# Order of the sync engine's loads and waits in the first pass: scatter indices, gather indices, keep rows and x1 stores

A Trainium2 kernel in raw Bass, reviewed for correctness before it was run.

## The reference

~~~python
import numpy as np
import jax
import jax.numpy as jnp
def _softmax(x, axis=-1):
    return jax.nn.softmax(x, axis=axis)
def _gelu(x):
    return jax.nn.gelu(x, approximate=True)
def _silu(x):
    return jax.nn.silu(x)
def _sigmoid(x):
    return jax.nn.sigmoid(x)
def _layernorm(x, axis=-1, eps=1e-05):
    m = jnp.mean(x, axis=axis, keepdims=True)
    v = jnp.var(x, axis=axis, keepdims=True)
    return (x - m) / jnp.sqrt(v + eps)
def _scatter_add(tgt, idx, src, axis=0):
    return tgt.at[idx].add(src)
def _segment_sum(src, seg, n):
    return jax.ops.segment_sum(src, seg, n)
kernel_name = 'mk_gnn_preln_d2_gnn_r64_a2e471'
def setup_inputs(seed: int=0):
    np.random.seed(seed)
    _w = jnp.asarray
    def _rec_inputs():
        import jax
        import jax.numpy as jnp
        _gk = jax.random.key(seed)
        x = -0.0003713 + 1 * jax.random.normal(jax.random.fold_in(_gk, 1), (100000, 128), jnp.float32)
        src = jax.random.randint(jax.random.fold_in(_gk, 2), (50000,), 0, 100000, jnp.int32)
        dst = jax.random.randint(jax.random.fold_in(_gk, 3), (50000,), 0, 100000, jnp.int32)
        _o = jnp.argsort(dst, stable=True)
        src = src[_o]
        dst = dst[_o]
        edge_attr_20 = jax.random.uniform(jax.random.fold_in(_gk, 12), (50000, 20), jnp.float32, 0.0, 1)
        edge_weight = jax.random.uniform(jax.random.fold_in(_gk, 13), (50000,), jnp.float32, 0.0, 0.999998)
        return (x, src, dst, edge_attr_20, edge_weight)
    x, src, dst, edge_attr_20, edge_weight = _rec_inputs()
    def _L0_gnn_setup():
        import jax, jax.numpy as jnp
        import numpy as np
        N_NODES = 100000
        N_EDGES = 25000
        IN_DIM = 128
        HEADS = 4
        OUT_C = 32
        NEG_SLOPE = 0.2
        key = jax.random.key(seed)
        ks = jax.random.split(key, 8)
        x = jax.random.normal(ks[0], (N_NODES, IN_DIM), dtype=jnp.float32)
        s = float(np.sqrt(2.0 / (IN_DIM + HEADS * OUT_C)))
        W_l = jax.random.normal(ks[1], (IN_DIM, HEADS * OUT_C), dtype=jnp.float32) * s
        b_l = jnp.zeros((HEADS * OUT_C,), dtype=jnp.float32)
        W_r = jax.random.normal(ks[2], (IN_DIM, HEADS * OUT_C), dtype=jnp.float32) * s
        b_r = jnp.zeros((HEADS * OUT_C,), dtype=jnp.float32)
        att = jax.random.normal(ks[3], (HEADS, OUT_C), dtype=jnp.float32) * float(np.sqrt(2.0 / (HEADS + OUT_C)))
        bias = jnp.zeros((HEADS * OUT_C,), dtype=jnp.float32)
        src = jax.random.randint(ks[4], (N_EDGES,), 0, N_NODES, dtype=jnp.int64)
        dst = jax.random.randint(ks[5], (N_EDGES,), 0, N_NODES, dtype=jnp.int64)
        dst = jnp.where(dst == src, (dst + 1) % N_NODES, dst)
        return {'x': x, 'W_l': W_l, 'b_l': b_l, 'W_r': W_r, 'b_r': b_r, 'att': att, 'bias': bias, 'src': src, 'dst': dst}
    _L0_gnn_all = _L0_gnn_setup()
    _L0_gnn_in = {k: v for k, v in _L0_gnn_all.items() if k in ('W_l', 'b_l', 'W_r', 'b_r', 'att', 'bias')}
    del _L0_gnn_all
    def _L1_gnn_setup():
        import jax, jax.numpy as jnp
        import numpy as np
        LOG2 = float(np.log(2.0))
        def shifted_softplus(x):
            return jax.nn.softplus(x) - LOG2
        key = jax.random.key(seed)
        ks = jax.random.split(key, 12)
        n_atoms, n_edges = (20000, 10000)
        n_atom_basis, n_rbf, n_filters = (128, 20, 128)
        s = lambda fan_in: 1.0 / np.sqrt(fan_in)
        return {'x': jax.random.normal(ks[0], (n_atoms, n_atom_basis), jnp.float32), 'f_ij': jax.random.uniform(ks[1], (n_edges, n_rbf), jnp.float32), 'rcut_ij': jax.random.uniform(ks[2], (n_edges,), jnp.float32), 'idx_i': jnp.sort(jax.random.randint(ks[3], (n_edges,), 0, n_atoms)), 'idx_j': jax.random.randint(ks[4], (n_edges,), 0, n_atoms), 'W_in2f': jax.random.normal(ks[5], (n_atom_basis, n_filters), jnp.float32) * s(n_atom_basis), 'Wf1': jax.random.normal(ks[6], (n_rbf, n_filters), jnp.float32) * s(n_rbf), 'bf1': jnp.zeros((n_filters,), jnp.float32), 'Wf2': jax.random.normal(ks[7], (n_filters, n_filters), jnp.float32) * s(n_filters), 'bf2': jnp.zeros((n_filters,), jnp.float32), 'Wo1': jax.random.normal(ks[8], (n_filters, n_atom_basis), jnp.float32) * s(n_filters), 'bo1': jnp.zeros((n_atom_basis,), jnp.float32), 'Wo2': jax.random.normal(ks[9], (n_atom_basis, n_atom_basis), jnp.float32) * s(n_atom_basis), 'bo2': jnp.zeros((n_atom_basis,), jnp.float32)}
    _L1_gnn_all = _L1_gnn_setup()
    _L1_gnn_in = {k: v for k, v in _L1_gnn_all.items() if k in ('W_in2f', 'Wf1', 'bf1', 'Wf2', 'bf2', 'Wo1', 'bo1', 'Wo2', 'bo2')}
    del _L1_gnn_all
    return {'x': x, 'src': src, 'dst': dst, 'edge_attr_20': edge_attr_20, 'edge_weight': edge_weight, 'L0_gnn_W_l': _L0_gnn_in['W_l'], 'L0_gnn_b_l': _L0_gnn_in['b_l'], 'L0_gnn_W_r': _L0_gnn_in['W_r'], 'L0_gnn_b_r': _L0_gnn_in['b_r'], 'L0_gnn_att': _L0_gnn_in['att'], 'L0_gnn_bias': _L0_gnn_in['bias'], 'L1_gnn_W_in2f': _L1_gnn_in['W_in2f'], 'L1_gnn_Wf1': _L1_gnn_in['Wf1'], 'L1_gnn_bf1': _L1_gnn_in['bf1'], 'L1_gnn_Wf2': _L1_gnn_in['Wf2'], 'L1_gnn_bf2': _L1_gnn_in['bf2'], 'L1_gnn_Wo1': _L1_gnn_in['Wo1'], 'L1_gnn_bo1': _L1_gnn_in['bo1'], 'L1_gnn_Wo2': _L1_gnn_in['Wo2'], 'L1_gnn_bo2': _L1_gnn_in['bo2']}
def reference(x, src, dst, edge_attr_20, edge_weight, L0_gnn_W_l, L0_gnn_b_l, L0_gnn_W_r, L0_gnn_b_r, L0_gnn_att, L0_gnn_bias, L1_gnn_W_in2f, L1_gnn_Wf1, L1_gnn_bf1, L1_gnn_Wf2, L1_gnn_bf2, L1_gnn_Wo1, L1_gnn_bo1, L1_gnn_Wo2, L1_gnn_bo2):
    import jax
    import jax.numpy as jnp
    def _L0_gnn_ref(x, W_l, b_l, W_r, b_r, att, bias, src, dst):
        import jax, jax.numpy as jnp
        import numpy as np
        N_NODES = 100000
        N_EDGES = 25000
        IN_DIM = 128
        HEADS = 4
        OUT_C = 32
        NEG_SLOPE = 0.2
        N = x.shape[0]
        H, C = att.shape
        x_l = (x @ W_l + b_l).reshape(N, H, C)
        x_r = (x @ W_r + b_r).reshape(N, H, C)
        loop = jnp.arange(N, dtype=src.dtype)
        s = jnp.concatenate([src, loop])
        d = jnp.concatenate([dst, loop])
        m = x_l[s] + x_r[d]
        m = jnp.where(m >= 0, m, NEG_SLOPE * m)
        e = jnp.einsum('ehc,hc->eh', m, att)
        seg_max = jax.ops.segment_max(e, d, num_segments=N)
        e = jnp.exp(e - seg_max[d])
        denom = jax.ops.segment_sum(e, d, num_segments=N)
        alpha = e / denom[d]
        out = jax.ops.segment_sum(alpha[:, :, None] * x_l[s], d, num_segments=N)
        return out.reshape(N, H * C) + bias
    def _L1_gnn_ref(x, f_ij, rcut_ij, idx_i, idx_j, W_in2f, Wf1, bf1, Wf2, bf2, Wo1, bo1, Wo2, bo2):
        import jax, jax.numpy as jnp
        import numpy as np
        LOG2 = float(np.log(2.0))
        def shifted_softplus(x):
            return jax.nn.softplus(x) - LOG2
        n_atoms = x.shape[0]
        h = x @ W_in2f
        Wij = shifted_softplus(f_ij @ Wf1 + bf1) @ Wf2 + bf2
        Wij = Wij * rcut_ij[:, None]
        msg = h[idx_j] * Wij
        agg = jax.ops.segment_sum(msg, idx_i, num_segments=n_atoms)
        out = shifted_softplus(agg @ Wo1 + bo1) @ Wo2 + bo2
        return out
    h = jnp.maximum(_layernorm(x, axis=-1), 0.0)
    x = x + _L0_gnn_ref(h, L0_gnn_W_l, L0_gnn_b_l, L0_gnn_W_r, L0_gnn_b_r, L0_gnn_att, L0_gnn_bias, src, dst)
    h = jnp.maximum(_layernorm(x, axis=-1), 0.0)
    x = x + _L1_gnn_ref(h, edge_attr_20, edge_weight, src, dst, L1_gnn_W_in2f, L1_gnn_Wf1, L1_gnn_bf1, L1_gnn_Wf2, L1_gnn_bf2, L1_gnn_Wo1, L1_gnn_bo1, L1_gnn_Wo2, L1_gnn_bo2)
    return x
_drawn_inputs = setup_inputs
def setup_inputs(seed=0):
    import zlib
    import numpy as np
    out = dict(_drawn_inputs(seed))
    spreads = {'L0_gnn_b_l': (0.0, 0.1),
     'L0_gnn_b_r': (0.0, 0.8),
     'L0_gnn_bias': (0.0, 0.1),
     'L1_gnn_bf1': (0.0, 0.8),
     'L1_gnn_bf2': (0.0, 0.62),
     'L1_gnn_bo1': (0.0, 0.1),
     'L1_gnn_bo2': (0.0, 0.1)}
    factors = {'edge_attr_20': 3.116, 'edge_weight': 2.974}
    for name, (base, spread) in spreads.items():
        noise = np.random.default_rng([zlib.crc32(name.encode()), seed]).standard_normal(out[name].shape)
        drawn = base * np.exp(spread * noise) if base else spread * noise
        out[name] = jnp.asarray(drawn.astype(out[name].dtype))
    for name, factor in factors.items():
        out[name] = (out[name] * factor).astype(out[name].dtype)
    return out
~~~

## The kernel before

This version passed the check below.

Parts that the change does not touch are left out, as marked.

~~~python
from contextlib import ExitStack
import concourse.bass as bass
from concourse import mybir
P = 128
F = 128
HEADS = 4
HC = F // HEADS
TILES = 4
C = TILES * P
J = 16
GROUP = J * P
QUADS = J // 4
J_ACT = J - 2
DST_ACT = 0
RX = 4
RN = 2
EPS = 1e-5
SLOPE = 0.2
SKIP = 1 << 20
EARLY = (1, 1)
ALU = mybir.AluOpType
ACT = mybir.ActivationFunctionType
F32 = mybir.dt.float32
BF16 = mybir.dt.bfloat16
I32 = mybir.dt.int32
def turn(k, u):
    return k + u // 2 + 1
def gnn(nc, x, src, dst, edge_attr, edge_weight, W_l, b_l, W_r, b_r, att, bias,
        W_in, Wf1, bf1, Wf2, bf2, Wo1, bo1, Wo2, bo2, out):
    N = x.shape[0]
    E = src.shape[0]
    RBF = edge_attr.shape[1]
    NC = -(-E // C)
    NC += NC % 2
    NG = -(-N // GROUP)
    FULL = E // C
    REST = E - FULL * C
    assert NG == NC // 2
    assert REST and NC == FULL + 1 and NC <= P and NC >= 6 and NG >= 4
    x1_dram = nc.dram_tensor("x1_dram", (N, F), F32).ap()
    x1_end_dram = nc.dram_tensor("x1_end_dram", (NC, P, TILES * F), F32).ap()
    sum_dram = nc.dram_tensor("sum_dram", (N + C, F), F32).ap()
    goes_dram = nc.dram_tensor("goes_dram", (NC, C), BF16).ap()
    src_dram = nc.dram_tensor("src_dram", (NC, C), F32).ap()
    keep_dram = nc.dram_tensor("keep_dram", (NC, C), BF16).ap()
    weight_dram = nc.dram_tensor("weight_dram", (NC, C), F32).ap()
    attr_dram = nc.dram_tensor("attr_dram", (NC * C, RBF), F32).ap()
    with ExitStack() as ctx:
        def sb(name, shape, dt=F32):
            return ctx.enter_context(nc.sbuf_tensor(name, shape, dt))
        def two(name, shape, dt=F32):
            return [sb(f"{name}{i}", shape, dt) for i in range(2)]
        def sem(name):
            return ctx.enter_context(nc.semaphore(name))
        def sems(name, n=2):
            return [sem(f"{name}{i}") for i in range(n)]
        bank = [ctx.enter_context(nc.psum_tensor(f"bank{i}", [P, 512], F32)) for i in range(8)]
# ... lines 58 to 75 left out
        ones3 = sb("ones3", [3, 512], BF16)
        index = sb("index", [P, 12 * NC], I32)
        columns = sb("columns", [P, 8 * NC])
        dump = sb("dump", [P, TILES])
# ... lines 80 to 89 left out
        with ExitStack() as place:
            def at(name, shape, dt=F32):
                return place.enter_context(nc.sbuf_tensor(name, shape, dt))
# ... lines 93 to 165 left out
                     "sq2": sb(f"{name}_sq2{i}", [P, n]),
                     "var": sb(f"{name}_var{i}", [P, n]),
                     "log": sb(f"{name}_log{i}", [P, n]),
                     "rstd": sb(f"{name}_rstd{i}", [P, n]),
                     "shift": sb(f"{name}_shift{i}", [P, n])}
                    for i in range(rings)]
        stat_d = stat("stat_d", J, 2)
        stat_e = stat("stat_e", 2 * TILES, 2)
        gidx = [sb(f"gidx{i}", [P, 8], I32) for i in range(2)]
        sidx = [sb(f"sidx{i}", [P, 4], I32) for i in range(2)]
        load_const = sem("load_const"); pool_setup = sem("pool_setup")
        load_raw = sem("load_raw"); load_weight = sem("load_weight")
        pool_step = sem("pool_step"); sync_step = sem("sync_step")
        setup = sem("setup")
        weights_ready = sem("weights_ready")
        keep_ready = sem("keep_ready"); index_turned = sem("index_turned")
        index_ready = sem("index_ready"); store_setup = sem("store_setup"); parts = sem("parts")
        xd_loaded = sems("xd_loaded", RX); x1_stored = sems("x1_stored", RN)
        d_six = sem("d_six"); d_sumdif = sem("d_sumdif"); d_sq = sem("d_sq"); d_var = sem("d_var")
        d_log = sem("d_log"); d_rstd = sem("d_rstd"); d_shift = sem("d_shift")
        d_norm_act = sem("d_norm_act"); d_norm_dve = sem("d_norm_dve")
        d_turned = sem("d_turned"); d_relu = sem("d_relu"); d_mm = sem("d_mm"); d_x1_ready = sem("d_x1_ready")
        gidx_loaded = sems("gidx_loaded"); keep_loaded = sems("keep_loaded")
        src_gathered = sems("src_gathered"); dst_gathered = sems("dst_gathered")
        cleared = sem("cleared"); early_scattered = sems("early_scattered"); end_stored = sems("end_stored")
        six = sem("six"); sumdif = sem("sumdif"); sq = sem("sq"); var = sem("var")
        log_var = sem("log_var"); rstd = sem("rstd"); shift = sem("shift")
        norm_src = sem("norm_src"); norm_dst = sem("norm_dst")
        turned_src = sem("turned_src"); turned_dst = sem("turned_dst")
        h_dst = sem("h_dst")
        self_mm = sem("self_mm"); v_mm = sem("v_mm"); edge_mm = sem("edge_mm"); base_mm = sem("base_mm")
        self_relu = sem("self_relu"); v_copied = sem("v_copied"); edge_relu = sem("edge_relu")
        score_mm = sem("score_mm"); max_carry = sem("max_carry"); max_scan = sem("max_scan")
        dif_decay = sem("dif_decay"); dif_score = sem("dif_score")
        exp_decay = sem("exp_decay"); exp_score = sem("exp_score"); exp_self = sem("exp_self")
        decay = sem("decay"); weighted = sem("weighted"); den_scan = sem("den_scan"); sum_scan = sem("sum_scan")
        den_all = sem("den_all"); den_log = sem("den_log"); den_rec = sem("den_rec")
        base_ready = sem("base_ready"); att_out = sem("att_out"); out_turned = sem("out_turned")
        x1_ready = sem("x1_ready"); early_ready = sem("early_ready")
        b_x_ld = sems("b_x_ld"); b_fa_ld = sems("b_fa_ld"); b_goes_ld = sems("b_goes_ld"); b_w_ld = sems("b_w_ld")
        b_src_ld = sems("b_src_ld"); sidx_ld = sems("sidx_ld"); b_col_ld = sems("b_col_ld")
        x1_scattered = sems("x1_scattered"); added = sems("added")
        ones_set = sem("ones_set"); b_six = sem("b_six"); b_sumdif = sem("b_sumdif"); b_sq = sem("b_sq")
        b_var = sem("b_var"); b_logv = sem("b_logv"); b_rstd = sem("b_rstd"); b_shift = sem("b_shift")
        b_norm = sem("b_norm"); b_xo_ready = sem("b_xo_ready")
        b_fa_turned = sem("b_fa_turned"); b_f_ready = sem("b_f_ready"); b_z1 = sem("b_z1")
        b_abs_done = sem("b_abs_done"); b_exp_done = sem("b_exp_done"); b_ln_done = sem("b_ln_done")
        b_s1_ready = sem("b_s1_ready"); b_turned = sem("b_turned"); b_h_ready = sem("b_h_ready")
        b_hf = sem("b_hf"); b_filter = sem("b_filter"); b_neg_ready = sem("b_neg_ready")
        b_fill_ready = sem("b_fill_ready"); b_t_ready = sem("b_t_ready"); b_msg_ready = sem("b_msg_ready")
        b_msg_turned = sem("b_msg_turned"); b_part1 = sem("b_part1"); b_rest1 = sem("b_rest1"); b_part2 = sem("b_part2"); b_part3 = sem("b_part3"); b_same_ready = sem("b_same_ready")
        b_before_ready = sem("b_before_ready"); b_count = sem("b_count"); b_dup_ready = sem("b_dup_ready")
        b_at_ready = sem("b_at_ready"); b_summed = sem("b_summed"); b_sum_ready = sem("b_sum_ready")
        f_x1_ld = sems("f_x1_ld", RX); f_sum_ld = sems("f_sum_ld", RX); out_stored = sems("out_stored", RN)
        f_turned = sem("f_turned"); f_abs = sem("f_abs")
        f_exp = sem("f_exp"); f_ln = sem("f_ln"); f_s = sem("f_s"); f_y = sem("f_y"); f_out = sem("f_out")
        N_CONST = 17
        N_RAW = 9
        in_slot = [len(range(i, NG, RN)) for i in range(RN)]
        HALF = NC // 2
        bound = N - 1
        ROUNDS = (NG - 1 - RX) // RX
        def early(s):
            return EARLY[s] * F
        def late(s):
            return 16 * (TILES - EARLY[1 - s])
        def node_rows(a, g):
            start = g * GROUP if not isinstance(g, int) or g < NG - 1 else N - GROUP
            return a[bass.ds(start, GROUP), :].rearrange("(p j) f -> p (j f)", p=P)
        block = ctx.enter_context(nc.Block())
        @block.sync
        def _(sp):
            def const(tile, a):
                sp.dma_start(tile, a).then_inc(load_const, 16)
            for tile, a in ((wl, W_l), (wr, W_r), (win, W_in), (wf2, Wf2), (wo1, Wo1), (wo2, Wo2)):
                const(tile[:, :], a)
            const(wf1[0:RBF, :], Wf1)
            const(wf1[RBF:RBF + 1, :], bf1.rearrange("(a f) -> a f", a=1))
            const(cols[:, 0:1], att.rearrange("h (c o) -> (h c) o", o=1))
            for n, a in enumerate((b_l, b_r)):
                const(cols[:, 1 + n:2 + n], a.rearrange("(f o) -> f o", o=1))
            for n, a in enumerate((bf2, bo1)):
                const(cols[:, 4 + n:5 + n], a.rearrange("(f o) -> f o", o=1))
            for n, a in enumerate((b_l, bias, bo2)):
                const(rows3[:, n * F:(n + 1) * F], a.rearrange("(a f) -> a f", a=1).broadcast_to([3, F]))
            const(bo2_all[:, :], bo2.rearrange("(a f) -> a f", a=1).broadcast_to([P, F]))
            sp.wait_ge(pool_setup, 1)
            def by_chunk(i, r0, r1, a):
                sp.dma_start(raw[r0:r1, i, :], a.rearrange("(r c) -> r c", c=C)).then_inc(load_raw, 16)
            def part(i, r, c0, a):
                sp.dma_start(raw[r:r + 1, i, c0:c0 + a.shape[0]], a.rearrange("(o c) -> o c", o=1)).then_inc(load_raw, 16)
            by_chunk(0, 0, FULL, src[0:FULL * C])
            part(0, FULL, 0, src[FULL * C:E])
            by_chunk(1, 0, FULL, dst[0:FULL * C])
            part(1, FULL, 0, dst[FULL * C:E])
            by_chunk(2, 0, FULL, dst[1:FULL * C + 1])
            part(2, FULL, 0, dst[FULL * C + 1:E])
            part(3, 0, 1, dst[0:C - 1])
            by_chunk(3, 1, FULL, dst[C - 1:FULL * C - 1])
            part(3, FULL, 0, dst[FULL * C - 1:E - 1])
            sp.dma_start(weight_f[0:FULL, :], edge_weight[0:FULL * C].rearrange("(r c) -> r c", c=C)).then_inc(load_weight, 16)
            sp.dma_start(weight_f[FULL:NC, 0:REST], edge_weight[FULL * C:E].rearrange("(r c) -> r c", r=1)).then_inc(load_weight, 16)
            for g in range(RX):
                sp.dma_start(d_x[g][:, :], node_rows(x, g)).then_inc(xd_loaded[g], 16)
            sp.wait_ge(pool_setup, 2)
            flat = attr_dram.rearrange("e r -> (e r)")
            sp.dma_start(flat[0:E * RBF].rearrange("(a b) -> a b", a=400),
                         edge_attr.rearrange("e r -> (e r)").rearrange("(a b) -> a b", a=400)).then_inc(store_setup, 16)
            pad_rows = (NC * C - E) * RBF // 32
            sp.dma_start(flat[E * RBF:NC * C * RBF].rearrange("(a b) -> a b", b=32), zero[0:pad_rows, 0:32]).then_inc(store_setup, 16)
            sp.wait_ge(load_weight, 32)
            sp.dma_start(weight_dram, weight_f[0:NC, :]).then_inc(store_setup, 16)
            sp.wait_ge(keep_ready, 4)
            sp.dma_start(keep_dram, keep_b[0:NC, :]).then_inc(store_setup, 16)
            sp.dma_start(goes_dram, goes_b[0:NC, :]).then_inc(store_setup, 16)
            sp.dma_start(src_dram, rawf[0:NC, 0, :]).then_inc(store_setup, 16)
            def load(g, slot):
                sp.dma_start(d_x[slot][:, :], node_rows(x, g)).then_inc(xd_loaded[slot], 16)
            def store(g, slot):
                sp.wait_ge(d_x1_ready, QUADS * g + QUADS)
                sp.dma_start(node_rows(x1_dram, g), d_x1[slot % RN][:, :]).then_inc(x1_stored[slot % RN], 16)
            with sp.Fori(0, ROUNDS) as m:
                for i in range(RX):
                    store(m * RX + i, i)
                    load(m * RX + i + RX, i)
            for g in range(ROUNDS * RX, NG):
                if g == NG - 1:
                    sp.wait_ge(x1_stored[(g - 1) % RN], 16 * in_slot[(g - 1) % RN])
                store(g, g % RX)
                if g + RX < NG:
                    load(g + RX, g % RX)
            sp.wait_ge(store_setup, 96)
            sp.wait_ge(index_ready, 3)
            sum_flat = sum_dram.rearrange("n f -> (n f)")
            def clear(k):
                if isinstance(k, int) and k == NG - 1:
                    sp.dma_start(sum_flat[k * GROUP * F:(N + C) * F].rearrange("(p m) -> p m", p=P), zero[:, :]).then_inc(cleared, 16)
                else:
                    sp.dma_start(sum_flat[bass.ds(k * GROUP * F, GROUP * F)].rearrange("(p m) -> p m", p=P),
                                 zero[:, 0:J * F]).then_inc(cleared, 16)
            def load_gidx(k, u):
                s = u % 2
                sp.dma_start(gidx[s][:, :], index[:, bass.ds(12 * (2 * k + u), 8)]).then_inc(gidx_loaded[s], 16)
            def step_a(k, u, t0, gather=True, keep=True, end=True):
                s = u % 2
                if gather:
                    sp.wait_ge(src_gathered[s], 64 * turn(k, u))
                    sp.wait_ge(dst_gathered[s], 64 * turn(k, u))
                    load_gidx(k, u + 2)
                if keep:
                    if t0 >= 2:
                        sp.wait_ge(sum_scan, 2 * k + u - 1)
                    sp.dma_start(a_keep[s][:, :], keep_dram[bass.ds(2 * k + u, 1), :].broadcast_to([P, C])).then_inc(keep_loaded[s], 16)
                if end and t0 >= 3:
                    if t0 >= 5:
                        sp.wait_ge(early_scattered[1 - s], 16 * EARLY[1 - s] * turn(k, u - 5))
                        sp.sem_inc(sync_step, 1)
                    sp.dma_start(sidx[1 - s][:, :], index[:, bass.ds(12 * (2 * k + u - 3) + 8, 4)]).then_inc(sidx_ld[1 - s], 16)
                    sp.wait_ge(x1_ready, 2 * k + u - 2)
                    sp.dma_start(x1_end_dram[bass.ds(2 * k + u - 3, 1), :, :].rearrange("o p f -> (o p) f"),
                                 a_x1[1 - s][:, :]).then_inc(end_stored[1 - s], 16)
            load_gidx(0, 0)
            load_gidx(0, 1)
            for u in range(4):
                step_a(0, u, u)
                if u % 2:
                    clear(u // 2)
            with sp.Fori(2, HALF - 1) as k:
                for u in range(2):
                    step_a(k, u, 4 + u)
                clear(k)
            for u in range(5):
                step_a(HALF - 1, u, 4 + u, gather=False, keep=u < 2)
            clear(HALF - 1)
            for s in range(2):
                sp.wait_ge(end_stored[s], 16 * HALF)
                sp.wait_ge(early_scattered[s], 16 * EARLY[s] * HALF)
            sp.wait_ge(index_ready, 4)
            def load_rows_b(k, u, t0):
                s = u % 2
                t = 2 * k + u
                if t0 >= 2:
                    sp.wait_ge(b_xo_ready, t - 1)
                    sp.sem_inc(sync_step, 1)
                    sp.wait_ge(b_norm, t - 1)
                    sp.sem_inc(sync_step, 1)
                sp.dma_start(b_x[s][:, :], x1_end_dram[bass.ds(NC - 1 - t, 1), :, :].rearrange("o p f -> (o p) f")).then_inc(b_x_ld[s], 16)
                if t0 >= 2:
                    sp.wait_ge(x1_scattered[s], late(s) * turn(k, u - 2))
                    sp.sem_inc(sync_step, 1)
                sp.dma_start(sidx[s][:, :], index[:, bass.ds(12 * (NC - 1 - t) + 8, 4)]).then_inc(sidx_ld[s], 16)
                if t0 >= 2:
                    sp.wait_ge(b_fa_turned, t - 1)
                    sp.sem_inc(sync_step, 1)
                sp.dma_start(b_fa[s][:, :], attr_dram[bass.ds((NC - 1 - t) * C, C), :].rearrange("(p j) r -> p (j r)", p=P)).then_inc(b_fa_ld[s], 16)
            def step_b(k, u, t0, ahead=True):
                s = u % 2
                t = 2 * k + u
                if ahead:
                    load_rows_b(k, u + 1, t0 + 1)
                if t0 >= 2:
                    sp.wait_ge(b_msg_ready, t - 1)
                    sp.sem_inc(sync_step, 1)
                sp.dma_start(b_goes[s][:, :], goes_dram[bass.ds(NC - 1 - t, 1), :].broadcast_to([P, C])).then_inc(b_goes_ld[s], 16)
                sp.dma_start(b_w[s][:, :], weight_dram[bass.ds(NC - 1 - t, 1), :].broadcast_to([P, C])).then_inc(b_w_ld[s], 16)
                if t0 >= 2:
                    sp.wait_ge(b_at_ready, t - 1)
                    sp.sem_inc(sync_step, 1)
                sp.dma_start(b_src[s][:, :], src_dram[bass.ds(NC - 1 - t, 1), :].broadcast_to([P, C])).then_inc(b_src_ld[s], 16)
                sp.dma_start(b_col[s][:, :], columns[:, bass.ds(8 * (NC - 1 - t), 8)]).then_inc(b_col_ld[s], 16)
            load_rows_b(0, 0, 0)
            for u in range(4):
                step_b(0, u, u)
            with sp.Fori(2, HALF - 1) as k:
                for u in range(2):
                    step_b(k, u, 4 + u)
            step_b(HALF - 1, 0, 4)
            step_b(HALF - 1, 1, 5, ahead=False)
            for s in range(2):
                sp.wait_ge(x1_scattered[s], late(s) * HALF)
            def load_sums(g, slot):
                sp.dma_start(f_sums[slot][:, :], node_rows(sum_dram, g)).then_inc(f_sum_ld[slot], 16)
            def load_x1(g, slot):
                sp.dma_start(d_x[slot][:, :], node_rows(x1_dram, g)).then_inc(f_x1_ld[slot], 16)
            def step_f(g, slot, more=True):
                if more or g + RX < NG:
                    sp.wait_ge(f_turned, QUADS * g + QUADS)
                    load_sums(g + RX, slot)
                if more or g + RX - 1 < NG:
                    load_x1(g + RX - 1, (slot - 1) % RX)
                sp.wait_ge(f_out, QUADS * g + QUADS)
                sp.dma_start(node_rows(out, g), d_x1[slot % RN][:, :]).then_inc(out_stored[slot % RN], 16)
            load_x1(0, 0)
            for s in range(2):
                sp.wait_ge(added[s], 64 * HALF)
            for g in range(RX):
                load_sums(g, g)
                if 0 < g < RX - 1:
                    load_x1(g, g)
            with sp.Fori(0, ROUNDS) as m:
                for i in range(RX):
                    step_f(m * RX + i, i)
            for g in range(ROUNDS * RX, NG):
                if g == NG - 1:
                    sp.wait_ge(out_stored[(g - 1) % RN], 16 * in_slot[(g - 1) % RN])
                step_f(g, g % RX, more=False)
            for i in range(RN):
                sp.wait_ge(out_stored[i], 16 * in_slot[i])
        @block.gpsimd
        def _(pool):
            pool.memset(raw[:, 0, :], 0)
            pool.memset(raw[:, 1, :], SKIP)
            pool.memset(raw[:, 2:4, :], -1)
            pool.memset(weight_f[:, :], 0.0).then_inc(pool_setup, 1)
            pool.memset(zero[:, :], 0.0).then_inc(pool_setup, 1)
            pool.memset(lower[:, :], 0.0)
            pool.memset(ident[:, :], 0.0)
            pool.memset(ones3[:, :], 1.0).then_inc(pool_setup, 1)
            pool.wait_ge(pool_setup, 3)
            pool.affine_select(out=ident[:, :], in_=ident[:, :], compare_op=ALU.not_equal, fill=1.0, base=0,
                               pattern=[[-1, P]], channel_multiplier=1)
            pool.affine_select(out=lower[:, :].rearrange("p (j c) -> p j c", j=TILES),
                               in_=lower[:, :].rearrange("p (j c) -> p j c", j=TILES), compare_op=ALU.is_ge, fill=1.0, base=0,
                               pattern=[[0, TILES], [-1, P]], channel_multiplier=1)
            pool.iota(dump_i[:, :], pattern=[[P, TILES]], base=N, channel_multiplier=1).then_inc(pool_setup, 1)
            pool.wait_ge(index_ready, 3)
            pool.wait_ge(store_setup, 96)
            def gathers(k, u, t0):
                s = u % 2
                pool.wait_ge(gidx_loaded[s], 16 * turn(k, u))
                if t0 >= 2:
                    pool.wait_ge(norm_src, 2 * k + u - 1)
                pool.sem_inc(pool_step, 1)
                for j in range(TILES):
                    pool.indirect_dma_start(a_xs[s][:, j * F:(j + 1) * F], None, x,
                                            bass.IndirectOffsetOnAxis(ap=gidx[s][:, j:j + 1], axis=0)).then_inc(src_gathered[s], 16)
                if t0 >= 2:
                    pool.wait_ge(base_ready, 2 * k + u - 1)
                    pool.sem_inc(pool_step, 1)
                for j in range(TILES):
                    pool.indirect_dma_start(a_xd[s][:, j * F:(j + 1) * F], None, x,
                                            bass.IndirectOffsetOnAxis(ap=gidx[s][:, 4 + j:5 + j], axis=0)).then_inc(dst_gathered[s], 16)
            def early_scatters(k, u):
                s = u % 2
                pool.wait_ge(sidx_ld[s], 16 * turn(k, u))
                pool.wait_ge(early_ready, 2 * k + u + 1)
                pool.sem_inc(pool_step, 1)
                for j in range(EARLY[s]):
                    pool.indirect_dma_start(x1_dram, bass.IndirectOffsetOnAxis(ap=sidx[s][:, j:j + 1], axis=0),
                                            a_xo[s][:, j * F:(j + 1) * F], None,
                                            bounds_check=bound, oob_is_err=False).then_inc(early_scattered[s], 16)
            for i in range(RN):
                pool.wait_ge(x1_stored[i], 16 * in_slot[i])
            for u in range(4):
                gathers(0, u, u)
            with pool.Fori(2, HALF) as k:
                for u in range(2):
                    gathers(k, u, 4)
                    early_scatters(k, u - 4)
            for u in range(4):
                early_scatters(HALF, u - 4)
            pool.wait_ge(cleared, 16 * NG)
            def scatters(k, u):
                s = u % 2
                pool.wait_ge(sidx_ld[s], 16 * (turn(k, u) + HALF))
                pool.wait_ge(b_xo_ready, 2 * k + u + 1)
                pool.sem_inc(pool_step, 1)
                for j in range(EARLY[1 - s], TILES):
                    pool.indirect_dma_start(x1_dram, bass.IndirectOffsetOnAxis(ap=sidx[s][:, j:j + 1], axis=0),
                                            b_xo[s][:, j * F:(j + 1) * F], None,
                                            bounds_check=bound, oob_is_err=False).then_inc(x1_scattered[s], 16)
            def adds(k, u, first=False):
# ... lines 478 to 480 left out
                if not first:
                    pool.wait_ge(added[1 - s], 64 * turn(k, u - 1))
                pool.sem_inc(pool_step, 1)
                for j in range(TILES):
                    pool.indirect_dma_start(sum_dram, bass.IndirectOffsetOnAxis(ap=b_at[s][:, j:j + 1], axis=0),
                                            b_sum[s][:, j * F:(j + 1) * F], None, compute_op=ALU.add).then_inc(added[s], 16)
            for u in range(4):
# ... lines 488 to 515 left out
        ONE = slice(0, 1)
        @block.vector
        def _(dve):
# ... lines 519 to 566 left out
            for i in range(3):
                dve.tensor_copy(index[:, :].rearrange("p (c i) -> p c i", i=12)[:, :, 4 * i:4 * i + 4],
                                bank[i][:, 0:4 * NC].rearrange("p (j c) -> p c j", j=4)).then_inc(index_ready, 1)
            dve.wait_ge(index_ready, 3)
            dve.tensor_copy(dump[:, :], dump_i[:, :])
            link(dve.tensor_copy(columns[:, :].rearrange("p (c i) -> p c i", i=8)[:, :, 0:4],
                                 index[:, :].rearrange("p (c i) -> p c i", i=12)[:, :, 0:4]))
            for j in range(TILES):
                last = dve.tensor_scalar(columns[:, :].rearrange("p (c i) -> p i c", i=8)[:, 4 + j, :],
# ... lines 576 to 585 left out
            def x1_d(g, slot, m, q):
                dve.wait_ge(d_mm, QUADS * g + q + 1)
                if q == 0 and not (isinstance(g, int) and g < RN):
                    dve.wait_ge(x1_stored[slot % RN], 16 * (RX // RN * m + slot // RN))
                dve.tensor_tensor(d_x1[slot % RN][:, q * 512:(q + 1) * 512], bank[2 + q % 2][:, :],
                                  d_x[slot][:, q * 512:(q + 1) * 512], ALU.add).then_inc(d_x1_ready, 1)
            def statistics_d(g, slot):
                if not (isinstance(g, int) and g < 2):
                    dve.wait_ge(d_norm_act, QUADS * (g - 1))
                    dve.wait_ge(d_norm_dve, g - 1)
                statistics(dve, stat_d[slot % 2], J, d_six, d_sumdif, d_sq, d_var, g, g + 1)
            def step_d(g, slot, m, front=True, back=True, back2=True, ahead=True):
# ... lines 598 to 605 left out
                if front:
                    dve.wait_ge(d_shift, g + 1)
                    if not (isinstance(g, int) and g < RN):
                        dve.wait_ge(d_turned, QUADS * (g - 1))
                    for j in range(J_ACT, J):
# ... lines 611 to 636 left out
            def sums_a(k, u):
                s = u % 2
                st = stat_e[s]
                dve.wait_ge(src_gathered[s], 64 * turn(k, u))
                for j in range(TILES):
                    dve.bn_stats(st["six"][:, j, :], a_xs[s][:, j * F:(j + 1) * F])
                dve.wait_ge(dst_gathered[s], 64 * turn(k, u))
                for j in range(TILES):
                    last = dve.bn_stats(st["six"][:, TILES + j, :], a_xd[s][:, j * F:(j + 1) * F])
# ... lines 646 to 658 left out
            def step_a(k, u, t0, ahead=True, front=True, mid=True, back=True):
# ... lines 660 to 662 left out
                if mid:
                    dve.wait_ge(score_mm, t)
                    dve.wait_ge(keep_loaded[o], 16 * turn(k, u - 1))
                    if t0 == 1:
                        dve.memset(a_max[o][:, 0:1], 0.0).then_inc(max_carry, 1)
# ... lines 668 to 677 left out
                if back:
                    dve.wait_ge(out_turned, t - 1)
                    if t0 >= 4:
                        dve.wait_ge(end_stored[s], 16 * turn(k, u - 4))
                    dve.tensor_tensor(a_x1[s][:, :], bank[7][:, :], a_base[s][:, :], ALU.add).then_inc(x1_ready, 1)
                if ahead:
                    sums_a(k, u + 1)
                if back:
                    dve.wait_ge(x1_ready, t - 1)
                    if t0 >= 4:
                        dve.wait_ge(early_scattered[s], 16 * EARLY[s] * turn(k, u - 4))
                    dve.tensor_tensor(a_xo[s][:, 0:early(s)], a_x1[s][:, 0:early(s)], bo_row[:, 0:early(s)], ALU.add).then_inc(early_ready, 1)
                if front:
# ... lines 691 to 734 left out
            for s in range(2):
                dve.wait_ge(end_stored[s], 16 * HALF)
                dve.wait_ge(early_scattered[s], 16 * EARLY[s] * HALF)
            dve.memset(b_f[:, :], 1.0).then_inc(ones_set, 1)
            def sums_b(k, u, t0):
                s = u % 2
                dve.wait_ge(b_x_ld[s], 16 * turn(k, u))
                for j in range(TILES):
                    last = dve.bn_stats(stat_e[s]["six"][:, j, :], b_x[s][:, j * F:(j + 1) * F])
                last.then_inc(b_six, 1)
                statistics(dve, stat_e[s], TILES, b_six, b_sumdif, b_sq, b_var, 2 * k + u, 2 * k + u + 1)
                if t0 >= 2:
                    dve.wait_ge(x1_scattered[s], late(s) * turn(k, u - 2))
                dve.tensor_tensor(b_xo[s][:, early(1 - s):], b_x[s][:, early(1 - s):], bo_row[:, early(1 - s):], ALU.add).then_inc(b_xo_ready, 1)
            def step_b(k, u, t0, ahead=True, front=True, mid=True, back=True):
# ... lines 750 to 752 left out
                if mid:
                    dve.wait_ge(b_hf, t)
                    dve.wait_ge(b_goes_ld[o], 16 * turn(k, u - 1))
                    dve.scalar_tensor_tensor(out=b_neg[:, :], in0=b_goes[o][:, :], scalar=1.0, in1=bank[3][:, :],
                                             op0=ALU.subtract, op1=ALU.mult).then_inc(b_neg_ready, 1)
                    dve.wait_ge(b_filter, t)
                    dve.wait_ge(b_w_ld[o], 16 * turn(k, u - 1))
                    dve.scalar_tensor_tensor(out=b_t[:, :], in0=bank[4][:, :], scalar=cols[:, 4:5], in1=b_w[o][:, :],
                                             op0=ALU.add, op1=ALU.mult).then_inc(b_t_ready, 1)
# ... lines 762 to 780 left out
                if back:
# ... lines 782 to 785 left out
                    if t0 >= 4:
                        dve.wait_ge(added[s], 64 * turn(k, u - 4))
                    dve.tensor_tensor(b_at[s][:, :], b_dup[:, :], b_col[s][:, 0:TILES], ALU.add).then_inc(b_at_ready, 1)
                if mid:
                    dve.wait_ge(b_src_ld[o], 16 * turn(k, u - 1))
                    dve.wait_ge(b_col_ld[o], 16 * turn(k, u - 1))
                    if t0 >= 3:
                        dve.wait_ge(b_summed, t - 2)
# ... lines 794 to 801 left out
                    own = b_same[o][:, :, :]
                    own = bass.AP(tensor=own.tensor, offset=own.offset, ap=[list(own.ap[0]), [C + P, TILES], [1, P]])
                    dve.tensor_tensor(b_before[:, :].rearrange("p (j c) -> p j c", j=TILES), own,
                                      lower[:, :].rearrange("p (j c) -> p j c", j=TILES), ALU.mult).then_inc(b_before_ready, 1)
# ... lines 806 to 847 left out
        def _(act):
            act.preload_act_table_set("natural_log_exp_and_others")
            def step_d(g, slot, front=True, back=True, ahead=True):
                if front:
                    act.wait_ge(d_shift, g + 1)
                    if not (isinstance(g, int) and g < RN):
                        act.wait_ge(d_turned, QUADS * (g - 1))
                for q in range(QUADS):
                    if back:
                        c = QUADS * (g - 1) + q
                        act.wait_ge(d_turned, c + 1)
                        if not (isinstance(c, int) and c < 2):
                            act.wait_ge(d_mm, c - 1)
                        act.activation(turned[q % 2][:, :], bank[q % 2][:, :], ACT.Relu).then_inc(d_relu, 1)
# ... lines 862 to 866 left out
                if ahead:
                    if not (isinstance(g, int) and g < 1):
                        act.wait_ge(d_norm_dve, g)
                    inverse_deviation(act, stat_d[(slot + 1) % 2], J, d_var, d_log, d_rstd, g + 2)
# ... lines 871 to 964 left out
            def step_b(k, u, t0, ahead=True, front=True, mid=True, back=True):
# ... lines 966 to 989 left out
                if back:
                    act.wait_ge(b_summed, t - 1)
                    if t0 >= 4:
                        act.wait_ge(added[s], 64 * turn(k, u - 4))
                    act.activation(b_sum[s][:, :], bank[6][:, :], ACT.Copy).then_inc(b_sum_ready, 1)
                if ahead:
# ... lines 996 to 1029 left out
        def _(pe):
# ... lines 1031 to 1045 left out
            def d_turn(g, slot, q):
                c = QUADS * g + q
                pe.wait_ge(d_norm_act, QUADS * g + q + 1)
                if q == QUADS - 1:
                    pe.wait_ge(d_norm_dve, g + 1)
                if not (isinstance(c, int) and c < 2):
                    pe.wait_ge(d_relu, c - 1)
                turn_tiles(bank[q % 2], d_n[slot % RN][:, q * 512:(q + 1) * 512]).then_inc(d_turned, 1)
            def d_multiply(g, q):
                c = QUADS * g + q
                to = bank[2 + q % 2]
                if not (isinstance(c, int) and c < 2):
                    pe.wait_ge(d_x1_ready, c - 1)
                pe.matmul(to[:, :], ones3[:, 0:P], bias_d3[:, :, :].rearrange("k j f -> k (j f)"), start=True, stop=False)
# ... lines 1060 to 1129 left out
            def step_b(k, u, t0, front=True, mid=True, back=True):
                s = u % 2
                t = 2 * k + u
                if front:
                    pe.wait_ge(b_fa_ld[s], 16 * turn(k, u))
                    if t0 >= 1:
                        pe.wait_ge(b_f_ready, t)
# ... lines 1137 to 1157 left out
                if back:
# ... lines 1159 to 1169 left out
                    for i in range(TILES):
                        for j in range(TILES):
                            for part in range(3):
                                last = pe.matmul(bank[6][:, i * F:(i + 1) * F], b_same[s][:, j, i * P:(i + 1) * P],
                                                 b_rows[s][:, part, j * F:(j + 1) * F],
                                                 start=(j == 0 and part == 0), stop=(j == TILES - 1 and part == 2))
                    last.then_inc(b_summed, 1)
                if front:
# ... lines 1178 to 1218 left out
_INS = ['x', 'src', 'dst', 'edge_attr_20', 'edge_weight', 'L0_gnn_W_l', 'L0_gnn_b_l', 'L0_gnn_W_r', 'L0_gnn_b_r',
        'L0_gnn_att', 'L0_gnn_bias', 'L1_gnn_W_in2f', 'L1_gnn_Wf1', 'L1_gnn_bf1', 'L1_gnn_Wf2', 'L1_gnn_bf2',
        'L1_gnn_Wo1', 'L1_gnn_bo1', 'L1_gnn_Wo2', 'L1_gnn_bo2']
def kernel(**inputs):
# ... lines 1223 to 1228 left out
    for name in _INS:
        a = _np.ascontiguousarray(inputs[name])
        arrays[f"in_{name}"] = a
        args.append(nc.dram_tensor(f"in_{name}", a.shape, _mybir.dt.from_np(a.dtype), kind="ExternalInput").ap())
    out = nc.dram_tensor("out", inputs['x'].shape, _mybir.dt.float32, kind="ExternalOutput").ap()
# ... lines 1234 to 1237 left out
~~~

## The change

In the first pass, from step 3 on, the sync queue loads four scatter-index columns, of which the GpSimd queue needs the first for its early x1 scatters. The change issues that load at the head of `step_a`, ahead of the waits for the gathers, the keep row and `x1_ready`. The indices are then in SBUF well before the scatter asks for them, so the scatter no longer queues behind unrelated waits. The guard on the previous scatter from the same slot moves with the load, and the store to `x1_end_dram` stays where it was.

~~~diff
--- before.py
+++ after.py
@@ -307,8 +307,13 @@
                 s = u % 2
                 sp.dma_start(gidx[s][:, :], index[:, bass.ds(12 * (2 * k + u), 8)]).then_inc(gidx_loaded[s], 16)
             def step_a(k, u, t0, gather=True, keep=True, end=True):
                 s = u % 2
+                if end and t0 >= 3:
+                    if t0 >= 5:
+                        sp.wait_ge(early_scattered[1 - s], 16 * EARLY[1 - s] * turn(k, u - 5))
+                        sp.sem_inc(sync_step, 1)
+                    sp.dma_start(sidx[1 - s][:, :], index[:, bass.ds(12 * (2 * k + u - 3) + 8, 4)]).then_inc(sidx_ld[1 - s], 16)
                 if gather:
                     sp.wait_ge(src_gathered[s], 64 * turn(k, u))
                     sp.wait_ge(dst_gathered[s], 64 * turn(k, u))
                     load_gidx(k, u + 2)
@@ -316,12 +321,8 @@
                     if t0 >= 2:
                         sp.wait_ge(sum_scan, 2 * k + u - 1)
                     sp.dma_start(a_keep[s][:, :], keep_dram[bass.ds(2 * k + u, 1), :].broadcast_to([P, C])).then_inc(keep_loaded[s], 16)
                 if end and t0 >= 3:
-                    if t0 >= 5:
-                        sp.wait_ge(early_scattered[1 - s], 16 * EARLY[1 - s] * turn(k, u - 5))
-                        sp.sem_inc(sync_step, 1)
-                    sp.dma_start(sidx[1 - s][:, :], index[:, bass.ds(12 * (2 * k + u - 3) + 8, 4)]).then_inc(sidx_ld[1 - s], 16)
                     sp.wait_ge(x1_ready, 2 * k + u - 2)
                     sp.dma_start(x1_end_dram[bass.ds(2 * k + u - 3, 1), :, :].rearrange("o p f -> (o p) f"),
                                  a_x1[1 - s][:, :]).then_inc(end_stored[1 - s], 16)
             load_gidx(0, 0)
~~~

## The check

The check is the build for the chip, then a run in the instruction-level simulator with its race detector on. The run must end, and the outputs must be finite and agree with the reference within bounds. The ways it can end:

A. it passes
B. a data race: two accesses to the same memory (SBUF, PSUM or DRAM) that nothing orders, a PSUM bank conflict among them
C. a semaphore race: a wait that different increments can meet, or an increment or clear that is not ordered with a wait and can change what the wait sees
D. deadlock or hang: instructions wait on each other for ever, whether the build finds the cycle, the simulator stops, or the run times out
E. NaN or inf turns up in an output or on the way
F. wrong values: finite, but they differ from the reference by more than the check allows
G. a read of memory that was never written or still holds another tile's data, or an access out of bounds
H. the build refuses the kernel: no space, an operand or instruction that the hardware rules do not allow, or a check of the builder such as low-precision accumulation
I. the chip stops the program with an error

## The review, before the run

Let t = 2k+u. NC = 98, HALF = 49, NG = 49. SP step t loads the scatter indices of chunk t-3 into `sidx[1 - s]`. The slot's previous content is chunk t-5.

**Least trusted: reuse of `sidx[1]` on even steps.** The only explicit guard is `if t0 >= 5: sp.wait_ge(early_scattered[1 - s], ...)`. The loop calls `step_a(k, u, 4 + u)`, so u=0 has t0 = 4 on every trip and the guard is never emitted there. The epilogue's u=0 (t = 96) also has t0 = 4.

In the old order those steps had an indirect guard. `sp.wait_ge(sum_scan, 2 * k + u - 1)` came before the load. It means chunk t-2 is scanned, which by the one-step lag of `mid` falls in DVE step t-1. In that step DVE writes `a_xo` after `dve.wait_ge(early_scattered[s], 16 * EARLY[s] * turn(k, u - 4))`, which there means chunk t-5. The scan itself is in unshown lines. It must follow the scores and precede `out_turned`, so it very probably comes later in the same step. The load now precedes that wait.

Take k=3, u=0, t=6. SP overwrites `sidx[1]` with chunk 3. Pool reads chunk 1's indices from it in `early_scatters(2, -3)`, issued after `gathers(2, 1)`, which is chunk 5.

What SP has seen by then, from step 5:
- `early_scattered[0]` for chunk 0, which is the other slot.
- `src_gathered[1]` and `dst_gathered[1]` for chunk 5. Pool issues those gathers before the scatter of chunk 1, so they say nothing about it.
- `sum_scan >= 4`, from DVE step 4, which waited for the scatter of chunk 0.
- `x1_ready >= 3`, also DVE step 4.
- `clear(k)`, which waits for nothing.

The missing wait would be `early_scattered[1] >= 16*1*turn(3,-5) = 16`. No visible chain implies it. Pool's read of `sidx[1][:, 0:1]` and SP's write of all four columns are therefore unordered. This repeats on every even step from 6 to 96. In practice the scatter probably reads first, so the values may be right, but a happens-before detector does not need the accesses to collide.

**Same hole, semaphore side.** The load of chunk 3 may also be issued before SP knows that the load of chunk 1 has landed. Both increment `sidx_ld[1]`, and Pool waits for 16. The Trainium skill's DMA page warns against two in-flight DMAs sharing one semaphore. The overlapping data write should be seen before the completion increment, so a data race is the likelier first report.

**Checked and found safe:**
- Odd steps keep the explicit wait: t=5 needs 16*turn(2,-4) = 16, which is chunk 0. Epilogue u=1 to 4 have t0 from 5 to 8 and are guarded.
- First writes at t=3 (`sidx[0]`) and t=4 (`sidx[1]`) have no earlier reader.
- Load count: t=3..100 gives chunks 0..97, 49 per slot, matching the second pass's `16 * (turn(k, u) + HALF)`.
- Deadlock: the hoisted wait at step t needs the scatter of chunk t-5, issued after gathers t-1. Those need gidx from SP step t-3 and `norm_src` and `base_ready` for chunk t-3. The scatter also needs `early_ready` for chunk t-5. None needs SP step t.
- `gidx`, `a_keep` and `a_x1` keep their own guards: the gather waits, `sum_scan`, and `x1_ready` with `end_stored`.
- `index` is complete after `sp.wait_ge(index_ready, 3)`.
- Shapes, dtypes, offsets and numerics are unchanged.

Chances: A 8%, B 66%, C 20%, D 2%, E 0.5%, F 2%, G 1%, H 0.3%, I 0.2%.

Forecast: B.

## The result

The version failed with a data race.

~~~text
RaceCondition: Single-core race (core 0)
WRITE(sidx1) without proper synchronization with prior op READ(sidx1) that updates early_scattered1 to 16, but this WRITE only waited on early_scattered1 >= 0. The current op is SDMA packets on HWDGE queue of SP (qSPDynamicHW) engines 0,1,2,3,4,5,6,7,8,9,10,11,12,13,14,15 (#155 on engine 0).
Prior Instruction I-939 :  PL DMACopy out=[dt.float32@x1_dram_set:[[128, 100000], [1, 128]]] in=[dt.float32@a_xo1_set:[[512, 128], [1, 128]], dt.int32@sidx1_set:[[4, 128], [1, 1]], R[Pool_val_99999_937]] queue=qPoolDynamic mode=Copy oob_is_err=False cce_op=AluOpType.bypass single_packet=False ant_dge_precooked=False  update:S[early_scattered1]+=16
Current Instruction I-249 :  SP DMACopy out=[dt.int32@sidx1_set:[[4, 128], [1, 4]]] in=[dt.int32@index_set:R[SP_tmp_247][[1176, 128], [1, 4]]] queue=qSPDynamicHW mode=Copy oob_is_err=True cce_op=AluOpType.bypass single_packet=False ant_dge_precooked=False  update:S[sidx_ld1]+=16
~~~

## The repair

A later version passed the same check. Against the failing version:

~~~diff
--- before.py
+++ after.py
@@ -321,28 +321,28 @@
                     if t0 >= 2:
                         sp.wait_ge(sum_scan, 2 * k + u - 1)
                     sp.dma_start(a_keep[s][:, :], keep_dram[bass.ds(2 * k + u, 1), :].broadcast_to([P, C])).then_inc(keep_loaded[s], 16)
                 if end and t0 >= 3:
                     sp.wait_ge(x1_ready, 2 * k + u - 2)
                     sp.dma_start(x1_end_dram[bass.ds(2 * k + u - 3, 1), :, :].rearrange("o p f -> (o p) f"),
                                  a_x1[1 - s][:, :]).then_inc(end_stored[1 - s], 16)
             load_gidx(0, 0)
             load_gidx(0, 1)
-            for u in range(4):
+            for u in range(6):
                 step_a(0, u, u)
                 if u % 2:
                     clear(u // 2)
-            with sp.Fori(2, HALF - 1) as k:
+            with sp.Fori(3, HALF - 1) as k:
                 for u in range(2):
-                    step_a(k, u, 4 + u)
+                    step_a(k, u, 6 + u)
                 clear(k)
             for u in range(5):
-                step_a(HALF - 1, u, 4 + u, gather=False, keep=u < 2)
+                step_a(HALF - 1, u, 6 + u, gather=False, keep=u < 2)
             clear(HALF - 1)
             for s in range(2):
                 sp.wait_ge(end_stored[s], 16 * HALF)
                 sp.wait_ge(early_scattered[s], 16 * EARLY[s] * HALF)
             sp.wait_ge(index_ready, 4)
             def load_rows_b(k, u, t0):
                 s = u % 2
                 t = 2 * k + u
                 if t0 >= 2:
~~~

## Which parts matter

Each of these was run through the same check:

- only the part of the repair at lines 330 to 330 (from `for u in range(4):`) of the failing version: failed with a data race, as before
- only the part of the repair at lines 334 to 339 (from `with sp.Fori(2, HALF - 1) as k:`) of the failing version: deadlocked ("DeadlockException: Deadlock detected! / simulate(): machine quiescent with 10 timeline(s) still parked — deadlock: /   core 0 I-1997: parked on SemWait { wait: SyncWait { sync_type: semaphore, id: 134, ant_name: Some("keep_loaded0"), wait_mode: sem_ge_reg, wait_value: None, wait_reg: Some("DVE_tmp_1994") }, receive_overhead_ns: 7 }")

## Why

**The fault.** The change moves the `sidx` load to the head of `step_a`. Its only guard there is `if t0 >= 5:` around `sp.wait_ge(early_scattered[1 - s], ...)`. `t0` is a Python number, so the test is decided once, when the loop body is built. The loop calls `step_a(k, u, 4 + u)`. With u = 0, `t0` is 4, and no guard is emitted for any trip.

Write t = 2k+u. Step t loads the indices of chunk t-3 over those of chunk t-5. Even steps write `sidx1`, and in the loop they write it with no wait for the scatter that last read it.

**How the message comes about.**
- `early_scattered1 to 16` is one increment. `EARLY[1]` is 1, so this is slot 1's first early scatter, that of chunk 1.
- The current write takes its `index` offset from a register (`R[SP_tmp_247]`), so it is in the loop; peeled steps and the epilogue have constant k.
- The loop's first write of `sidx1`, at t = 4, brings chunk 1's own indices. The scatter waits for it through `sidx_ld[1]`.
- The next is t = 6 (k = 3, u = 0), with chunk 3. It needs `early_scattered[1] >= 16*turn(3,-5) = 16`. SP has waited for 0, as printed.

SP's earlier waits do not cover it. The guard at t = 5 is on `early_scattered[0]`. The gathers of chunk 5, awaited at t = 5, stand before chunk 1's scatter in Pool's code. `sum_scan >= 4` and `x1_ready >= 3` come from DVE step 4, which in the lines shown awaits only slot 0's scatter.

**Why the old order passed.** At t = 6 the load stood after `sum_scan >= 5`, which is the scan of chunk 4 in DVE step 5. That step also waits for `early_scattered[1]` at `16*turn(2,-3) = 16`. The lines that issue the scan are left out, so its place after this wait is inferred from the earlier pass. The load also moved ahead of the waits for chunk 6's gathers, and no run separates the two.

**The repair.** The decisive edits are the two calls with `6 + u`. `t0` is now at least 6 in every loop trip and in the epilogue, so the guard is always emitted. At t = 6 it waits for 16; at t = 96 for 16*turn(48,-5) = 16*46, which covers chunks 1, 3, ..., 91. This is a true wait on the reader's completion, so it cures the fault.

`range(6)` and `Fori(3, ...)` go together: steps 4 and 5 leave the loop and become peeled steps. Step 4 needs no guard because it is the first write of `sidx1`. Step 5 still has its guard.

**The parts.**
- `range(6)` alone raced as before. The loop still has `t0` = 4 on even steps, and steps 4 and 5 are now issued twice; that run's message is not printed.
- Lines 334 to 339 alone deadlocked. SP's code goes from step 3 straight to step 6, whose first act is to wait for `early_scattered[1] >= 16`; the keep load stands after it. Pool's code has chunk 5's gathers, then chunk 1's scatter, which waits for `sidx_ld[1] >= 16`. That load belonged to the skipped step 4. So SP waits for Pool, and Pool for a load that is never issued. DVE, counted through chunk 4, needs `keep_loaded[0] >= 48` and has 32, from chunks 0 and 2. This fits the parked wait, though its printed value is a register.

**Not settled.** The loop and epilogue edits were not run apart, so whether the epilogue's t = 96 needs its own is not run. Passing `6 + u` while the loop still starts at 2 would make the guard at t = 4 a wait for 0; not run. The second worry, two loads in flight on `sidx_ld[1]`, is in no message printed.

## On a chip

It could do harm: if SP's load lands before chunk 1's scatter has read its offsets, those rows of x1 go to chunk 3's addresses, with no error. The Trainium skill's DMA page says the ordering a kernel author has between DMAs is a wait on the completion semaphore, and the code has no such wait here. Since SP first waits for chunk 5's gathers, the scatter probably has a head start, and nothing shown measures how often it would lose.

## The review in hindsight

The forecast was right, and so were the place and the numbers. The deciding step was reading `t0` as a build-time constant of the loop body: "The loop calls `step_a(k, u, 4 + u)`, so u=0 has t0 = 4 on every trip and the guard is never emitted there." The review then asked what had protected the even steps before the move and found `sum_scan`. It listed what SP had seen from step 5.

Its missing value, `16*1*turn(3,-5) = 16`, is the count in the tool's message, and the pair it named, Pool's read of `sidx[1]` against SP's write, is the pair reported. Its finding that the hoisted wait itself cannot deadlock agrees with the passing repair, which keeps the load at the head with the guard on. The 20% on a semaphore race was a fair second: no run shows whether that report would follow.

## What to carry to other kernels

When a load is moved ahead of a wait, list what that wait guarded indirectly through other engines, not only the guard that moves along with the load. In a hardware loop, work out each Python condition with the constant the body is built with: a step argument that stays just under a threshold leaves the guard out of every trip. When the number of peeled steps changes, check that the loop start and the step argument still agree with it; here one half of that edit still raced and the other half deadlocked.
